# A change to a kernel

A Trainium2 kernel in Tile for eight cores. Each change is traced through the code before it is run; then its result is given, and at the end why.

## The inputs

From the reference program:

~~~python
kernel_name = 'mk_xattn_seq_d2_seqx_r8_d16588'
~~~

The reference program's inputs, by name, type and shape, before any split over the cores:

~~~text
x: bfloat16 [8, 100, 128]
ctx_1024: bfloat16 [8, 1444, 128]
L0_xattn_wq: bfloat16 [128, 1024]
L0_xattn_wk: bfloat16 [128, 1024]
L0_xattn_wv: bfloat16 [128, 1024]
L0_xattn_wo: bfloat16 [1024, 128]
L0_xattn_norm_w: bfloat16 [128]
~~~

## The kernel

This version passes the check below.

~~~python
from concourse import bass, mybir
from concourse.masks import make_identity
BF = mybir.dt.bfloat16
F32 = mybir.dt.float32
ALU = mybir.AluOpType
ACT = mybir.ActivationFunctionType
AX = mybir.AxisListType
ET = mybir.EngineType
NQ, D, NH = 100, 128, 16
NKV = 1444
NT = 12
KT = [122, 122] + [120] * 10
OFF = [sum(KT[:t]) for t in range(NT)]
KW = [128 if t % 4 < 3 and t != 1 or t == NT - 1 else KT[t] for t in range(NT)]
HEADS = [0, 2, 1, 3, *range(4, NH, 2), *range(5, NH, 2)]
GROUPS = [(0, 4), (4, 4), (8, 4), (12, 3)]
LAST = len(GROUPS) - 1
BLOCKS = [(0, 4), (4, 8), (8, 10), (10, 12)]
SHIFT2 = 30.0
def input_shard_spec():
    b = ("core_a", "core_b", "hbm")
    return {
        "x": (b, None, None), "ctx_1024": (b, None, None), "L0_xattn_wv": (None, b), "L0_xattn_wo": (b, None),
    }
def kernel(tc, ins, outs):
    with tc.manual_schedule(engines={ET.PE, ET.Activation, ET.DVE, ET.SP, ET.Pool}):
        body(tc, ins, outs)
def body(tc, ins, outs):
    nc = tc.nc
    x, ctx = ins["x"], ins["ctx_1024"]
    wq, wk, wv, wo = (ins["L0_xattn_" + k] for k in ("wq", "wk", "wv", "wo"))
    nw = ins["L0_xattn_norm_w"]
    out = outs[0]
    v, s, g, pe, sy = nc.vector, nc.scalar, nc.gpsimd, nc.tensor, nc.sync
    with tc.sbuf_pool(name="sb", bufs=1) as sb, tc.sbuf_pool(name="pp", bufs=20) as pp, tc.sbuf_pool(
        name="pl", bufs=2
    ) as pl, tc.psum_pool(name="ps", bufs=4) as ps, tc.psum_pool(name="pc", bufs=2) as pc, tc.psum_pool(
        name="pm", bufs=2
    ) as pm:
        x_sb = sb.tile([NQ, D], BF, name="x_sb")
        nw_sb = sb.tile([D, 1], BF, name="nw_sb")
        wq_sb = sb.tile([D, 256], BF, name="wq_sb")
        wk_sb = sb.tile([D, 256], BF, name="wk_sb")
        wq_my = sb.tile([D, 128], BF, name="wq_my")
        wk_my = sb.tile([D, 128], BF, name="wk_my")
        wv_sb = sb.tile([D, 128], BF, name="wv_sb")
        wo_sb = sb.tile([128, D], BF, name="wo_sb")
        cn = sb.tile([122, NT, D], BF, name="cn")
        ca = sb.tile([122, NT, 132], BF, name="ca")
        c_main = ctx[0, 0:1440, :].rearrange("(p t) d -> p t d", t=NT)
        c_rest = ctx[0, 1440:1444, :].rearrange("(p t) d -> p t d", t=2)
        sy.dma_start(out=x_sb[:], in_=x[0, :, :])
        g.dma_start(out=nw_sb[:], in_=nw[:].unsqueeze(1))
        sy.dma_start(out=wk_sb[:], in_=wk[:, 0:256])
        sy.dma_start(out=wq_sb[:], in_=wq[:, 0:256])
        sy.dma_start(out=cn[0:120, 0:4, :], in_=c_main[:, 0:4, :])
        sy.dma_start(out=cn[120:122, 0:2, :], in_=c_rest)
        sy.dma_start(out=cn[0:120, 4:NT, :], in_=c_main[:, 4:NT, :])
        pid = sy.partition_id()
        sy.dma_start(out=wq_my[:], in_=wq[:, bass.ds(pid * 128, 128)])
        sy.dma_start(out=wk_my[:], in_=wk[:, bass.ds(pid * 128, 128)])
        sy.dma_start(out=wv_sb[:], in_=wv[:, :])
        sy.dma_start(out=wo_sb[:], in_=wo[:, :])
        ones = sb.tile([128, 128], BF, name="ones")
        v.memset(ones[:], 1.0)
        ident = sb.tile([128, 128], BF, name="ident")
        make_identity(nc, ident[:])
        eps = sb.tile([128, 1], F32, name="eps")
        v.memset(eps[:], 1e-6)
        tiny = sb.tile([128, 2], F32, name="tiny")
        s.preload_act_table_set("natural_log_exp_and_others")
        qT = sb.tile([128, 2, NQ], BF, name="qT")
        cT = sb.tile([D, NKV + 8], BF, name="cT")
        v.memset(cT[:, NKV : NKV + 8], 0.0)
        v.memset(ca[:, :, D : D + 1], 1.0)
        rl_all = sb.tile([128, 17], F32, name="rl_all")
        v.memset(rl_all[:], 1.0)
        mine = sb.tile([NQ, D], BF, name="mine")
        identf = sb.tile([128, 128], F32, name="identf")
        g.tensor_copy(identf[:], ident[:])
        def warm(n, w=128):
            d = pc.tile([128, 512], F32, name="c")
            for _ in range(n):
                pe.matmul(d[:, 0:w], lhsT=ones[:, 0:128], rhs=ones[:, 0:w], start=True, stop=True)
        def warm2(n):
            d = pc.tile([128, 512], F32, name="c")
            for _ in range(n):
                pe.matmul(d[:, 0:128], lhsT=ones[:, 0:128], rhs=ones[:, 0:128], start=True, stop=True)
        wqT = sb.tile([128, 2, D], BF, name="wqT")
        wvT = sb.tile([128, 2, D], BF, name="wvT")
        g.memset(wqT[:], 0.0)
        g.memset(wvT[:], 0.0)
        wkT = sb.tile([128, 2, D], BF, name="wkT")
        wkT_my = sb.tile([128, D], BF, name="wkT_my")
        ma_my = sb.tile([128, D], BF, name="ma_my")
        ma = sb.tile([128, 8, D], BF, name="ma")
        mx_my = sb.tile([128, 3 * D], BF, name="mx_my")
        mx = sb.tile([128, 8, 3 * D], BF, name="mx")
        def share(dst, src):
            with tc.collective(replica_groups=[list(range(8))], shared_outs=[dst[:]], sems=1) as cc:
                (recv,) = cc.sems
                cc.remote_dma_broadcast_einops(dst[:], src[:], remote_sem=recv, repeat="R p f -> S p R f")
                cc.wait_inc(recv, 16, acquire=[dst[:]])
        def transpose(pool, tag, src, evacs, k=128):
            t_ps = pool.tile([128, 1024], BF, name=tag)
            pe.transpose(t_ps[:, 0:k], src, ident[0:k, 0:k])
            for f in evacs:
                f(t_ps)
        xsq = sb.tile([NQ, D], F32, name="xsq")
        st = sb.tile([NQ, 4], F32, name="st")
        dg = sb.tile([NQ, 2, NQ], BF, name="dg")
        rb = sb.tile([128, 1, NQ], F32, name="rb")
        xT = sb.tile([D, NQ], BF, name="xT")
        xnT = sb.tile([D, NQ], BF, name="xnT")
        qk = sb.tile([D, NH * NQ], BF, name="qk")
        ctp = {}
        def ctx_evac(b, eng):
            o, w = OFF[b * 4], sum(KT[b * 4 : b * 4 + 4])
            eng(cT[:, o : o + w], ctp[b][:, 0:w])
        def ctx_transpose(b, eng):
            t_ps = pm.tile([128, 1024], BF, name="m")
            o = OFF[b * 4]
            for t in range(b * 4, b * 4 + 4):
                k = KT[t]
                pe.transpose(t_ps[:, OFF[t] - o : OFF[t] - o + k], cn[0:k, t, :], ident[0:k, 0:k])
            ctp[b] = t_ps
            if eng:
                ctx_evac(b, eng)
        qkp = {}
        def qk_evac(p0, n):
            m = n * NQ // 2 if p0 < 8 else 0
            if m:
                v.tensor_copy(qk[:, p0 * NQ : p0 * NQ + m], qkp[p0][:, 0:m])
            s.copy(qk[:, p0 * NQ + m : (p0 + n) * NQ], qkp[p0][:, m : n * NQ])
        def qk_proj(p0, n):
            qkp[p0] = k_ps = pm.tile([128, 512], F32, name="m")
            for p in range(p0, p0 + n):
                h = HEADS[p]
                w = mx[:, h // 2, 0:D] if h % 2 else ma[:, h // 2, :]
                pe.matmul(k_ps[:, (p - p0) * NQ : (p - p0 + 1) * NQ], lhsT=w, rhs=xnT[:], start=True, stop=True)
        vcopy, scopy = v.tensor_copy, s.copy
        warm(16)
        transpose(pm, "m", x_sb[:], [lambda p: v.tensor_scalar(xT[:], p[:, 0:NQ], nw_sb[:], None, op0=ALU.mult)], NQ)
        s.activation(xsq[:], x_sb[:], ACT.Square, accum_out=st[:, 0:1])
        s.activation(st[:, 1:2], st[:, 0:1], ACT.Ln, bias=eps[0:NQ], scale=1.0 / D)
        s.activation(st[:, 2:3], st[:, 1:2], ACT.Exp, scale=-0.5)
        v.tensor_scalar(dg[:, 0, :], ident[0:NQ, 0:NQ], st[:, 2:3], None, op0=ALU.mult)
        v.scalar_tensor_tensor(
            dg[:, 1, :], ident[0:NQ, 0:NQ], st[:, 2:3], dg[:, 0, :], op0=ALU.mult, op1=ALU.subtract
        )
        warm(3)
        t_ps = pm.tile([128, 1024], BF, name="m")
        for j in range(2):
            pe.transpose(t_ps[:, j * D : (j + 1) * D], wk_sb[:, j * D : (j + 1) * D], ident[:])
        s.copy(wkT[:], t_ps[:, 0 : 2 * D].rearrange("p (j d) -> p j d", j=2))
        warm(2)
        q_ps = ps.tile([128, 512], F32, name="s")
        for j in range(2):
            pe.matmul(
                q_ps[:, j * NQ : (j + 1) * NQ], lhsT=wq_sb[:, j * D : (j + 1) * D], rhs=xT[:], start=True, stop=True
            )
        s.copy(qT[:], q_ps[:, 0 : 2 * NQ].rearrange("p (j q) -> p j q", j=2))
        warm(1)
        r_ps = ps.tile([128, 512], F32, name="s")
        pe.matmul(r_ps[:, 0:NQ], lhsT=ones[0:NQ, :], rhs=dg[:, 0, :], start=True, stop=False)
        c_ps = pm.tile([128, 1024], BF, name="m")
        def c_part(t0, eng):
            for t in (t0, t0 + 1):
                pe.transpose(c_ps[:, OFF[t] : OFF[t] + KT[t]], cn[0 : KT[t], t, :], ident[0 : KT[t], 0 : KT[t]])
            o, w = OFF[t0], KT[t0] + KT[t0 + 1]
            eng(cT[:, o : o + w], c_ps[:, o : o + w])
        warm(2)
        pe.matmul(r_ps[:, 0:NQ], lhsT=ones[0:NQ, :], rhs=dg[:, 1, :], start=False, stop=True)
        v.tensor_copy(rb[:, 0, :], r_ps[:, 0:NQ])
        k_ps = [ps.tile([128, 512], F32, name="s"), pc.tile([128, 512], F32, name="c")]
        for j in range(2):
            for a in range(2):
                h = slice(a * 64, a * 64 + 64)
                pe.matmul(k_ps[a][:, j * NQ : (j + 1) * NQ], lhsT=wkT[h, j, :], rhs=qT[h, j, :], start=True, stop=True)
        c_part(0, scopy)
        for j in range(2):
            v.tensor_tensor(
                qk[:, j * 200 : (j + 1) * 200].rearrange("p (t q) -> p t q", t=2),
                k_ps[j][:, 0:200].rearrange("p (t q) -> p t q", t=2), rb[:].to_broadcast([128, 2, NQ]), op=ALU.mult,
            )
        g.tensor_tensor(xnT[:], xT[:], rb[:, 0, :], op=ALU.mult)
        warm(3)
        def pair(lhsT, rhs):
            o_ps = pm.tile([128, 512], F32, name="m")
            for a in range(2):
                pe.matmul(o_ps[:, a * D : (a + 1) * D], lhsT=lhsT[:, a, :], rhs=rhs[:], start=True, stop=True)
            return o_ps
        def by_head(dst):
            return [
                lambda p: v.tensor_copy(dst[0:64, 0, :], p[0:64, 0:128]),
                lambda p: v.tensor_copy(dst[64:128, 1, :], p[64:128, 0:128]),
            ]
        def m_a():
            transpose(pc, "c", wq_my[:], by_head(wqT))
        def m_b():
            transpose(pc, "c", wk_my[:], [lambda p: v.tensor_copy(wkT_my[:], p[:, 0:128])])
        def m_c():
            o_ps = pair(wqT, wkT_my)
            v.tensor_copy(ma_my[:], o_ps[:, 0:D])
            share(ma, ma_my)
            v.tensor_copy(mx_my[:, 0:D], o_ps[:, D : 2 * D])
        sy.dma_start(out=ca[0:120, :, 0:D], in_=c_main)
        sy.dma_start(out=ca[120:122, 0:2, 0:D], in_=c_rest)
        def wvo_a():
            transpose(pm, "m", wv_sb[:], by_head(wvT))
        def wvo_b():
            o_ps = pair(wvT, wo_sb)
            v.tensor_copy(mx_my[:, D : 3 * D], o_ps[:, 0 : 2 * D])
            share(mx, mx_my)
        def wvo(p):
            h = HEADS[p]
            return mx[:, h // 2, (1 + h % 2) * D : (2 + h % 2) * D]
        CT = sb.tile([D, NH * NQ], BF, name="CT")
        xa = sb.tile([NQ, D], F32, name="xa")
        steps = [(gi, t) for gi in range(len(GROUPS)) for t in range(NT)]
        acc, pts, lss, aps = {}, {}, {}, {}
        def score_first():
            w, k = KW[0], KT[0]
            pts[0] = pt = pp.tile([128, 400], BF, name="pt")
            for a in (0, 200):
                sp = ps.tile([128, 512], F32, name="s")
                pe.matmul(sp[0:w, 0:200], lhsT=cT[:, 0:w], rhs=qk[:, a : a + 200], start=True, stop=True)
                s.activation(pt[0:k, a : a + 200], sp[0:k, 0:200], ACT.Exp)
        def score(i):
            if i == 0:
                return score_first()
            gi, t = steps[i]
            q0, n, k = GROUPS[gi][0] * NQ, GROUPS[gi][1] * NQ, KT[t]
            sp = ps.tile([128, 512], F32, name="s")
            w = KW[t]
            pe.matmul(sp[0:w, 0:n], lhsT=cT[:, OFF[t] : OFF[t] + w], rhs=qk[:, q0 : q0 + n], start=True, stop=True)
            pt = pp.tile([128, 400], BF, name="pt")
            s.activation(pt[0:k, 0:n], sp[0:k, 0:n], ACT.Exp)
            pts[i] = pt
        def add(i):
            gi, t = steps[i]
            n, k = GROUPS[gi][1] * NQ, KT[t]
            eng = v if t % 3 or gi == LAST and t == 9 else g
            if t < 3:
                lss[gi, t] = pts[i]
            else:
                ls = lss[gi, t % 3]
                eng.tensor_tensor(ls[0:k, 0:n], ls[0:k, 0:n], pts[i][0:k, 0:n], op=ALU.add)
        def merge(gi, j):
            n, k = GROUPS[gi][1] * NQ, KT[j]
            a, b = lss[gi, 1], lss[gi, j]
            v.tensor_tensor(a[0:k, 0:n], a[0:k, 0:n], b[0:k, 0:n], op=ALU.add)
        def pv(i):
            gi, t = steps[i]
            n, k = GROUPS[gi][1] * NQ, KT[t]
            if t == 0:
                acc[gi] = pc.tile([128, 512], F32, name="c")
            pe.matmul(
                acc[gi][:, 0:n], lhsT=cn[0:k, t, :], rhs=pts[i][0:k, 0:n], start=(t == 0), stop=(t == NT - 1)
            )
        def evac(gi):
            p0, nh = GROUPS[gi]
            v.tensor_copy(CT[:, p0 * NQ : (p0 + nh) * NQ], acc[gi][:, 0 : nh * NQ])
        def l_mm(l_ps, src, k, nh, first, last):
            n = nh * NQ
            for h in range(nh):
                w = min(128, n - h * NQ)
                pe.matmul(
                    l_ps[0:w, h : h + 1], lhsT=src[0:k, h * NQ : h * NQ + w], rhs=ones[0:k, 0:1],
                    start=(first and h == 0), stop=last, skip_group_check=True,
                )
        def sums(gi):
            aps[gi, "l"] = l_ps = pm.tile([128, 512], F32, name="m")
            l_mm(l_ps, lss[gi, 1], 122, GROUPS[gi][1], True, True)
        def recip(gi):
            p0, nh = GROUPS[gi]
            v.reciprocal(rl_all[0:NQ, p0 : p0 + nh], aps[gi, "l"][0:NQ, 0:nh])
        def a_mm(gi, h0, h1):
            p0 = GROUPS[gi][0]
            aps[gi, h0] = pm.tile([128, 512], F32, name="m")
            for h in range(h0, h1):
                pe.matmul(
                    aps[gi, h0][0:NQ, (h - h0) * D : (h - h0 + 1) * D], lhsT=CT[:, (p0 + h) * NQ : (p0 + h + 1) * NQ],
                    rhs=wvo(p0 + h), start=True, stop=True,
                )
        def a_add(gi, h0, h):
            p = GROUPS[gi][0] + h
            v.scalar_tensor_tensor(
                xa[:], aps[gi, h0][0:NQ, (h - h0) * D : (h - h0 + 1) * D], rl_all[0:NQ, p : p + 1], xa[:] if p else x_sb[:],
                op0=ALU.mult, op1=ALU.add,
            )
        LAG = 3
        todo = {
            0: [lambda: c_part(2, vcopy)],
            1: [m_a, lambda: ctx_transpose(1, vcopy)],
            2: [m_b],
            3: [m_c],
            5: [lambda: ctx_transpose(2, vcopy)],
            6: [wvo_a],
            7: [wvo_b],
        }
        for gi in range(1, len(GROUPS)):
            e = gi * NT - (5 if gi > 1 else 4)
            qg = (GROUPS[gi][0], 4)
            todo.setdefault(e, []).append(lambda qg=qg: qk_proj(*qg))
            todo.setdefault(e + 1, []).append(lambda qg=qg: qk_evac(*qg))
        def later(i, f, *a):
            todo.setdefault(i, []).append(lambda: f(*a))
        for gi in range(LAST):
            e = (gi + 1) * NT
            a = e + 6
            later(e + 1, merge, gi, 2)
            later(e + 2, merge, gi, 0)
            for d, f in ((e + 3, evac), (e + 5, sums), (e + 6, recip)):
                later(d, f, gi)
            nh = GROUPS[gi][1]
            for h0, h1 in ((0, 3), (3, nh)) if nh > 4 else ((0, nh),):
                later(a, a_mm, gi, h0, h1)
                for h in range(h0, h1):
                    later(a + 1 + h - h0, a_add, gi, h0, h)
                a += 6
        n_steps = len(steps)
        first_adds = {i: [] for i in range(8)}
        first_adds.update({8: range(0, 5), 9: (5, 6), 10: (7, 8, 9), 11: (10,), 12: (11,)})
        for i in range(n_steps):
            score(i)
            for j in first_adds.get(i, [i - 1]):
                add(j)
            if i >= LAG:
                pv(i - LAG)
            for f in todo.get(i, []):
                f()
        p_last = sb.tile([122, NT * NQ], BF, name="p_last")
        lq = slice((NH - 1) * NQ, NH * NQ)
        def score_last(b):
            t0, t1 = BLOCKS[b]
            sp = ps.tile([128, 512], F32, name="s")
            for t in range(t0, t1):
                pe.matmul(
                    sp[:, (t - t0) * NQ : (t - t0 + 1) * NQ], lhsT=cT[:, OFF[t] : OFF[t] + 128], rhs=qk[:, lq],
                    start=True, stop=True,
                )
            s.activation(p_last[:, t0 * NQ : t1 * NQ], sp[0:122, 0 : (t1 - t0) * NQ], ACT.Exp)
        def pv_last(b):
            for t in range(*BLOCKS[b]):
                k = KT[t]
                pe.matmul(
                    acc_last[:, 0:NQ], lhsT=cn[0:k, t, :], rhs=p_last[0:k, t * NQ : (t + 1) * NQ],
                    start=(t == 0), stop=(t == NT - 1),
                )
        def l_last_mm(b):
            for t in range(*BLOCKS[b]):
                k, w = KT[t], min(128, (NT - t) * NQ)
                pe.matmul(
                    l_last[0:w, 0:1], lhsT=p_last[0:k, t * NQ : t * NQ + w], rhs=ones[0:k, 0:1],
                    start=(t == 0), stop=(t == NT - 1),
                )
        p0, nh = GROUPS[LAST]
        score_last(0)
        add(n_steps - 1)
        pv(n_steps - 3)
        score_last(1)
        pv(n_steps - 2)
        score_last(2)
        pv(n_steps - 1)
        score_last(3)
        merge(LAST, 2)
        merge(LAST, 0)
        acc_last = pc.tile([128, 512], F32, name="c")
        l_last = ps.tile([128, 512], F32, name="s")
        for b in range(len(BLOCKS)):
            pv_last(b)
            if b < 2:
                l_last_mm(b)
        l_last_mm(2)
        l_last_mm(3)
        s.copy(CT[:, lq], acc_last[:, 0:NQ])
        evac(LAST)
        sums(LAST)
        a_mm(LAST, 0, nh)
        recip(LAST)
        v.reciprocal(rl_all[0:NQ, NH - 1 : NH], l_last[0:NQ, 0:1])
        a_sb = sb.tile([NQ, nh + 1, D], BF, name="a_sb")
        for h in range(nh):
            src, rl = aps[LAST, 0][0:NQ, h * D : (h + 1) * D], rl_all[0:NQ, p0 + h : p0 + h + 1]
            v.tensor_scalar(a_sb[:, h, :], src, rl, None, op0=ALU.mult)
        xp_ps = pm.tile([128, 512], F32, name="m")
        pe.matmul(xp_ps[:, 0:NQ], lhsT=xa[:], rhs=identf[0:NQ, 0:NQ], start=True, stop=False)
        a_last = ps.tile([128, 512], F32, name="s")
        pe.matmul(a_last[0:NQ, 0:D], lhsT=CT[:, lq], rhs=wvo(NH - 1), start=True, stop=True)
        s.mul(a_sb[:, nh, :], a_last[0:NQ, 0:D], rl_all[0:NQ, NH - 1 : NH])
        warm2(3)
        for h in range(nh):
            pe.matmul(xp_ps[:, 0:NQ], lhsT=a_sb[:, h, :], rhs=ident[0:NQ, 0:NQ], start=False, stop=False)
        pe.matmul(xp_ps[:, 0:NQ], lhsT=a_sb[:, nh, :], rhs=ident[0:NQ, 0:NQ], start=False, stop=True)
        warm2(4)
        xpT = sb.tile([D, NQ], BF, name="xpT")
        s.copy(xpT[:], xp_ps[:, 0:NQ])
        blocks = [(0, 2), (2, 6), (6, 10), (10, 12)]
        s2 = [ps.tile([128, 512], F32, name="s") for _ in blocks]
        for sp, (t0, t1) in zip(s2, blocks):
            for t in range(t0, t1):
                pe.matmul(
                    sp[:, (t - t0) * NQ : (t - t0 + 1) * NQ], lhsT=cT[:, OFF[t] : OFF[t] + 128], rhs=xpT[:],
                    start=True, stop=True,
                )
        for h in range(nh):
            a_add(LAST, 0, h)
        v.scalar_tensor_tensor(
            xa[:], a_last[0:NQ, 0:D], rl_all[0:NQ, NH - 1 : NH], xa[:], op0=ALU.mult, op1=ALU.add
        )
        p2 = sb.tile([122, NT, NQ], BF, name="p2")
        for sp, (t0, t1) in zip(s2, blocks):
            s.activation(
                p2[:, t0:t1, :], sp[0:122, 0 : (t1 - t0) * NQ].rearrange("p (t q) -> p t q", q=NQ), ACT.Exp,
                bias=-SHIFT2,
            )
        c2 = pc.tile([128, 512], F32, name="c")
        for t in range(NT):
            k = KT[t]
            pe.matmul(c2[0:NQ, 0:129], lhsT=p2[0:k, t, :], rhs=ca[0:k, t, 0:129], start=(t == 0), stop=(t == NT - 1))
        rl2 = rl_all[0:NQ, NH : NH + 1]
        v.reciprocal(rl2, c2[0:NQ, 128:129])
        v.scalar_tensor_tensor(mine[:], c2[0:NQ, 0:D], rl2, xa[:], op0=ALU.mult, op1=ALU.add)
        okt = sb.tile([128, 2, NH + 1], F32, name="okt")
        cnt = sb.tile([128, 1], BF, name="cnt")
        fl = sb.tile([1, 1], F32, name="fl")
        v.tensor_scalar(okt[:, 0, :], rl_all[:], 1e-30, None, op0=ALU.is_gt)
        v.scalar_tensor_tensor(
            okt[:, 1, :], rl_all[:], 1e26, okt[:, 0, :], op0=ALU.is_lt, op1=ALU.mult, accum_out=cnt[:]
        )
        f_ps = pm.tile([128, 512], F32, name="m")
        pe.matmul(f_ps[0:1, 0:1], lhsT=cnt[:], rhs=ones[:, 0:1], start=True, stop=True)
        v.tensor_scalar(fl[:], f_ps[0:1, 0:1], 128.0 * (NH + 1) - 0.5, None, op0=ALU.is_gt)
        H = NQ // 2
        every = sb.tile([H, 8, 2 * D], BF, name="every")
        fe = sb.tile([1, 8, 1], F32, name="fe")
        ov = out[:, :, :].rearrange("r (p t) d -> p r (t d)", t=2)
        parts = [(0, 26), (26, H)]
        with tc.collective(replica_groups=[list(range(8))], shared_outs=[every[:], fe[:]], sems=3) as cc:
            for (a, b), sem in zip(parts, cc.sems):
                cc.remote_dma_broadcast_einops(
                    every[a:b], mine[2 * a : 2 * b, :], remote_sem=sem, repeat="R (p t) f -> S p R (t f)", sizes={"t": 2}
                )
            cc.remote_dma_broadcast_einops(fe[:], fl[:], remote_sem=cc.sems[2], repeat="R p f -> S p R f")
            for (a, b), sem in zip(parts, cc.sems):
                cc.wait_inc(sem, 16, acquire=[every[a:b]])
            cc.wait_inc(cc.sems[2], 16, acquire=[fe[:]])
        for a, b in parts:
            sy.dma_start(out=ov[a:b], in_=every[a:b])
        fs = sb.tile([1, 1], F32, name="fs")
        fi = sb.tile([1, 1], mybir.dt.int32, name="fi")
        v.tensor_reduce(fs[:], fe[:, :, 0], axis=AX.X, op=ALU.add)
        v.tensor_scalar(fi[:], fs[:], 7.5, None, op0=ALU.is_lt)
        bad = nc.values_load(fi[0:1, 0:1], min_val=0, max_val=1)
        def row_softmax(lhs, m, dst):
            sp = [ps.tile([128, 512], F32, name="s") for _ in range(3)]
            w = [sum(KT[b * 4 : b * 4 + 4]) for b in range(3)]
            mx = fbp.tile([128, 8], F32, name="mx")
            p = fbp.tile([128, NKV], BF, name="p")
            pT = fbp.tile([122, NT, 128], BF, name="pT")
            for b in range(3):
                o = OFF[b * 4]
                pe.matmul(sp[b][0:m, 0 : w[b]], lhsT=lhs, rhs=cT[:, o : o + w[b]], start=True, stop=True)
                v.tensor_reduce(mx[0:m, b : b + 1], sp[b][0:m, 0 : w[b]], axis=AX.X, op=ALU.max)
            v.tensor_reduce(mx[0:m, 3:4], mx[0:m, 0:3], axis=AX.X, op=ALU.max)
            v.tensor_scalar(mx[0:m, 3:4], mx[0:m, 3:4], -1.0, None, op0=ALU.mult)
            for b in range(3):
                o = OFF[b * 4]
                s.activation(
                    p[0:m, o : o + w[b]], sp[b][0:m, 0 : w[b]], ACT.Exp, bias=mx[0:m, 3:4],
                    accum_out=mx[0:m, 4 + b : 5 + b],
                )
            v.tensor_reduce(mx[0:m, 7:8], mx[0:m, 4:7], axis=AX.X, op=ALU.add)
            v.reciprocal(mx[0:m, 7:8], mx[0:m, 7:8])
            for b in range(3):
                tp = pm.tile([128, 1024], BF, name="m")
                for t in range(b * 4, b * 4 + 4):
                    o = (t % 4) * 128
                    pe.transpose(tp[0 : KT[t], o : o + m], p[0:m, OFF[t] : OFF[t] + KT[t]], ident[0:m, 0:m])
                for t in range(b * 4, b * 4 + 4):
                    o = (t % 4) * 128
                    v.tensor_copy(pT[0 : KT[t], t, 0:m], tp[0 : KT[t], o : o + m])
            c = pc.tile([128, 512], F32, name="c")
            for t in range(NT):
                k = KT[t]
                pe.matmul(c[0:m, 0:D], lhsT=pT[0:k, t, 0:m], rhs=cn[0:k, t, :], start=(t == 0), stop=(t == NT - 1))
            v.tensor_scalar(dst, c[0:m, 0:D], mx[0:m, 7:8], None, op0=ALU.mult)
        with tc.If(bad != 0):
            with tc.sbuf_pool(name="fb", bufs=2) as fbp:
                with tc.For_i(0, NH * NQ, NQ) as q0:
                    lq = fbp.tile([D, NQ], BF, name="lq")
                    v.tensor_copy(lq[:], qk[:, bass.ds(q0, NQ)])
                    cf = fbp.tile([NQ, D], BF, name="cf")
                    row_softmax(lq[:], NQ, cf[:])
                    tp = pm.tile([128, 1024], BF, name="m")
                    pe.transpose(tp[:, 0:NQ], cf[:], ident[0:NQ, 0:NQ])
                    v.tensor_copy(CT[:, bass.ds(q0, NQ)], tp[:, 0:NQ])
                aT2 = ps.tile([128, 512], F32, name="s")
                a2 = ps.tile([128, 512], F32, name="s")
                for p in range(NH):
                    cq = CT[:, p * NQ : (p + 1) * NQ]
                    pe.matmul(aT2[:, 0:NQ], lhsT=wvo(p), rhs=cq, start=(p == 0), stop=False)
                    pe.matmul(a2[0:NQ, 0:D], lhsT=cq, rhs=wvo(p), start=(p == 0), stop=(p == NH - 1))
                pe.matmul(aT2[:, 0:NQ], lhsT=x_sb[:], rhs=ident[0:NQ, 0:NQ], start=False, stop=True)
                xpT2 = fbp.tile([D, NQ], BF, name="xpT2")
                v.tensor_copy(xpT2[:], aT2[:, 0:NQ])
                xa2 = fbp.tile([NQ, D], F32, name="xa2")
                v.tensor_tensor(xa2[:], a2[0:NQ, 0:D], x_sb[:], op=ALU.add)
                c2f = fbp.tile([NQ, D], F32, name="c2f")
                row_softmax(xpT2[:], NQ, c2f[:])
                fin = fbp.tile([128, D], BF, name="fin")
                v.memset(fin[:], 0.0)
                v.tensor_tensor(fin[0:NQ, :], c2f[:], xa2[:], op=ALU.add)
                ev2 = fbp.tile([128, 8, D], BF, name="ev2")
                with tc.collective(replica_groups=[list(range(8))], shared_outs=[ev2[:]], sems=1) as cc:
                    (recv,) = cc.sems
                    cc.remote_dma_broadcast_einops(ev2[:], fin[:], remote_sem=recv, repeat="R p f -> S p R f")
                    cc.wait_inc(recv, 16, acquire=[ev2[:]])
                sy.dma_start(out=out[:, :, :].rearrange("r q d -> q r d"), in_=ev2[0:NQ, :, :])
~~~

## The check

Each version is built for the chip and then run in the instruction-level simulator with its race detector on. The run must end, and the outputs must be finite and agree with the reference within bounds. A version can fail by a data race, a semaphore race, a deadlock, NaN or inf, wrong values, a read of memory that it has not written, or a refusal by the build. The simulator fills memory that was never written with NaN and refuses most reads of bytes that still belong to an earlier tile. Tile gives a tile its slot at its first write; tiles of one tag take their slots in the order in which the code first writes them, while other ready work may be reordered; a deadlock over slots is found when the kernel is built.

## Change 1, to the kernel above

~~~diff
--- before.py
+++ after.py
@@ -109,7 +109,6 @@
         xsq = sb.tile([NQ, D], F32, name="xsq")
         st = sb.tile([NQ, 4], F32, name="st")
         dg = sb.tile([NQ, 2, NQ], BF, name="dg")
-        rb = sb.tile([128, 1, NQ], F32, name="rb")
         xT = sb.tile([D, NQ], BF, name="xT")
         xnT = sb.tile([D, NQ], BF, name="xnT")
         qk = sb.tile([D, NH * NQ], BF, name="qk")
@@ -169,21 +168,20 @@
                 pe.transpose(c_ps[:, OFF[t] : OFF[t] + KT[t]], cn[0 : KT[t], t, :], ident[0 : KT[t], 0 : KT[t]])
             o, w = OFF[t0], KT[t0] + KT[t0 + 1]
             eng(cT[:, o : o + w], c_ps[:, o : o + w])
-        warm(2)
+        c_part(0, scopy)
+        warm(0)
         pe.matmul(r_ps[:, 0:NQ], lhsT=ones[0:NQ, :], rhs=dg[:, 1, :], start=False, stop=True)
-        v.tensor_copy(rb[:, 0, :], r_ps[:, 0:NQ])
         k_ps = [ps.tile([128, 512], F32, name="s"), pc.tile([128, 512], F32, name="c")]
         for j in range(2):
             for a in range(2):
                 h = slice(a * 64, a * 64 + 64)
                 pe.matmul(k_ps[a][:, j * NQ : (j + 1) * NQ], lhsT=wkT[h, j, :], rhs=qT[h, j, :], start=True, stop=True)
-        c_part(0, scopy)
         for j in range(2):
             v.tensor_tensor(
                 qk[:, j * 200 : (j + 1) * 200].rearrange("p (t q) -> p t q", t=2),
-                k_ps[j][:, 0:200].rearrange("p (t q) -> p t q", t=2), rb[:].to_broadcast([128, 2, NQ]), op=ALU.mult,
+                k_ps[j][:, 0:200].rearrange("p (t q) -> p t q", t=2), r_ps[:, 0:NQ].unsqueeze(1).to_broadcast([128, 2, NQ]), op=ALU.mult,
             )
-        g.tensor_tensor(xnT[:], xT[:], rb[:, 0, :], op=ALU.mult)
+        v.tensor_tensor(xnT[:], xT[:], r_ps[:, 0:NQ], op=ALU.mult)
         warm(3)
         def pair(lhsT, rhs):
             o_ps = pm.tile([128, 512], F32, name="m")
@@ -292,12 +290,12 @@
         LAG = 3
         todo = {
             0: [lambda: c_part(2, vcopy)],
-            1: [m_a, lambda: ctx_transpose(1, vcopy)],
-            2: [m_b],
+            1: [m_a, m_b],
+            2: [lambda: ctx_transpose(1, vcopy)],
             3: [m_c],
             5: [lambda: ctx_transpose(2, vcopy)],
             6: [wvo_a],
-            7: [wvo_b],
+            8: [wvo_b],
         }
         for gi in range(1, len(GROUPS)):
             e = gi * NT - (5 if gi > 1 else 4)
@@ -364,8 +362,7 @@
         score_last(2)
         pv(n_steps - 1)
         score_last(3)
-        merge(LAST, 2)
-        merge(LAST, 0)
+        evac(LAST)
         acc_last = pc.tile([128, 512], F32, name="c")
         l_last = ps.tile([128, 512], F32, name="s")
         for b in range(len(BLOCKS)):
@@ -375,15 +372,19 @@
         l_last_mm(2)
         l_last_mm(3)
         s.copy(CT[:, lq], acc_last[:, 0:NQ])
-        evac(LAST)
-        sums(LAST)
+        l_ps = pm.tile([128, 512], F32, name="m")
+        for j in (0, 1, 2):
+            l_mm(l_ps, lss[LAST, j], KT[j], nh, j == 0, j == 2)
         a_mm(LAST, 0, nh)
-        recip(LAST)
         v.reciprocal(rl_all[0:NQ, NH - 1 : NH], l_last[0:NQ, 0:1])
+        v.reciprocal(rl_all[0:NQ, p0 : p0 + nh], l_ps[0:NQ, 0:nh])
         a_sb = sb.tile([NQ, nh + 1, D], BF, name="a_sb")
-        for h in range(nh):
+        for h in (0, 2, 1):
             src, rl = aps[LAST, 0][0:NQ, h * D : (h + 1) * D], rl_all[0:NQ, p0 + h : p0 + h + 1]
-            v.tensor_scalar(a_sb[:, h, :], src, rl, None, op0=ALU.mult)
+            if h == 2:
+                s.mul(a_sb[:, h, :], src, rl)
+            else:
+                v.tensor_scalar(a_sb[:, h, :], src, rl, None, op0=ALU.mult)
         xp_ps = pm.tile([128, 512], F32, name="m")
         pe.matmul(xp_ps[:, 0:NQ], lhsT=xa[:], rhs=identf[0:NQ, 0:NQ], start=True, stop=False)
         a_last = ps.tile([128, 512], F32, name="s")
~~~

### Trace

1. Hunks in order.
 - Hunk 1 drops the SBUF tile `rb`.
 - Hunk 2 moves `c_part(0, scopy)` ahead of the second `r_ps` matmul, turns `warm(2)` into `warm(0)`, and drops the copy `r_ps` to `rb`. The two `qk` multiplies now take `r_ps[:, 0:NQ].unsqueeze(1).to_broadcast(...)`. The `xnT` multiply moves from `g` to `v` and reads `r_ps`.
 - Hunk 3 puts `m_b` at step 1, `ctx_transpose(1)` at step 2 and `wvo_b` at step 8.
 - Hunk 4 replaces the two last merges with `evac(LAST)`.
 - Hunk 5 sums the last group's three partial sums on PE into a new `l_ps` (pool `pm`, tag `m`), reorders the reciprocals, and puts head 2 of `a_sb` on ScalarE.

2. Removed name `rb`. Its readers were the two `qk` multiplies and the `xnT` multiply, and all three are rewritten. No later line names `rb`, so no name dangles.

3. `c_part(0)` moved earlier. It writes `c_ps` columns 0..244 from `cn[0:122, 0, :]` and `cn[0:122, 1, :]`, filled by the loads of `cn[0:120, 0:4, :]` and `cn[120:122, 0:2, :]`. Does it disturb the open `r_ps` group? `r_ps` is in pool `ps` and `c_ps` in `pm`, so they are in different banks. A transpose clears bits only in its own bank, so the `dg[:, 1, :]` matmul with `start=False` still adds. In `pm`, with two slots, the x transpose, `t_ps` and `c_ps` come in that order, and the first is free after `xT`. That holds.

4. `warm(0)` calls `pc.tile` and runs zero matmuls. With no first write the tile takes no slot, and nothing waits on it.

5. The `qk` multiplies, for j = 0 and j = 1. Output: `qk[:, j*200:(j+1)*200]`, bf16 in SBUF. First input: `k_ps[j][:, 0:200]`, where `k_ps` is `[ps.tile(...), pc.tile(...)]`, so it is PSUM for both j. Second input: `r_ps[:, 0:NQ]` with a broadcast step, and `r_ps = ps.tile(...)` is PSUM too. The shapes agree at [128, 2, 100].
 Is the operand pair legal on VectorE? The Trainium skill's page "PSUM — Partial Sum Buffer" says a VectorE instruction may take at most one tensor input from PSUM, and that the chip reads the second as zeros without an error. Its exceptions are pointer scalars and certain match-instruction pairs. `r_ps[:, 0:NQ]` is a full tensor operand of `tensor_tensor`, so neither applies. Previously the copy `v.tensor_copy(rb[:, 0, :], r_ps[:, 0:NQ])` put that operand in SBUF, and the diff deletes it.

6. Consequence if the instruction were executed as the chip does. `qk[:, 0:400]` would be k × 0 = 0, so every score of group 0 is 0, every exp is 1, and heads 0, 2, 1, 3 average the context uniformly. The row sums would be 1444 and the reciprocal about 7e-4, inside the bounds 1e-30 and 1e26, so the flag stays good and the fallback is skipped. That would be finite and wrong. A builder that checks operand rules would refuse the instruction before this. The printed lines do not show which layer enforces the rule.

7. `v.tensor_tensor(xnT[:], xT[:], r_ps[:, 0:NQ])`: `xT` is SBUF and only `r_ps` is PSUM. That is legal on VectorE, and the move off GpSimd was needed because GpSimd has no PSUM access. `r_ps` holds its slot in `ps` until this read. Tag `s` then carries `q_ps`, `r_ps`, `k_ps[0]` and the score tiles over four slots, and the read does not depend on any of the later ones.

8. Schedule changes.
 - Step 1: `m_a` and `m_b` use tag `c` before `acc[0]` is first written by `pv(0)` at i = 3.
 - Step 2: `ctx_transpose(1)` writes `cT` for t = 4..7 before `score(4)`. Before that, t = 2 reads columns 244..372, and `c_part(2)` at step 0 fills 244..484. At t = 3 the width is `KT[3]` = 120, ending at 484.
 - Step 3: `m_c` reads `wqT` and `wkT_my`, both traced at step 1.
 - Step 8: `wvo_b` comes before `qk_proj(4, 4)`, since the latter is appended to the list. Positions 4..7 are heads 4, 6, 8, 10, all even, so `ma` alone is read. The first use of `mx` for values is `a_mm(0, ...)` at step 18.
 No read precedes its writer.

9. `evac(LAST)` now follows `pv(n_steps - 1)`, the matmul with t = 11 and `stop=True`. It writes `CT` columns 1200..1500; `s.copy` writes 1500..1600. These are disjoint.

10. `l_ps` accumulation, n = 300.
 - j = 0, h = 0: w = 128, `start=True`, clears the bank over four quadrants. h = 1 (w = 128) and h = 2 (w = 100, also four quadrants) find clear bits and overwrite columns 1 and 2.
 - j = 1, all heads: `start=False`, adds.
 - j = 2: 120 rows, adds, stop.
 The rows of `lss[3, 0..2]` are 122, 122, 120, as the exps wrote them. The adds for t = 9, 10 and 11 precede in the code: `add(n_steps - 1)` is t = 11. The unmerged sums therefore total correctly.

11. Slots of tag `m` at the end: `l_ps`, `aps[LAST, 0]`, `xp_ps`, `f_ps`. `xp_ps` takes the `l_ps` slot after the reciprocal, and `f_ps` takes the slot of `aps[LAST, 0]` after `a_add`, or of `xp_ps` after `xpT`. No read of `l_ps` waits on `xp_ps`, so no cycle appears.

12. `s.mul(a_sb[:, 2, :], src, rl)`: ScalarE reads PSUM with a [100, 1] pointer scale from `rl_all`, which the reciprocal has written. VectorE reads the same bank for heads 0 and 1, and Tile serializes same-bank pairs of two engines. No collision remains.

13. Weighing. Every hunk closes except the two `qk` multiplies, which give VectorE two PSUM tensor inputs on every schedule. That is an operand rule and is visible when the instruction is built, so a refusal by the build is forecast first. Zeros in group 0, hence wrong values, are the second possibility; a simulator that reads both operands would let it pass.

Verdict before the run: the build refuses it (chance of passing: 14 in 100).

### Result

The version was refused by the build.

~~~text
AssertionError: tensor_tensor: in0 and in1 cannot both be in PSUM; an instruction reads at most one non-scalar input from PSUM (copy one to SBUF first)
~~~

## Trying a fix

Step 5 found this fault: the message's tensor_tensor is the `qk` multiply, in0 being `k_ps[j]` and in1 the broadcast `r_ps`. Restoring `rb` and its copy puts in1 in SBUF for both j; the `xnT` multiply has one PSUM input and stays.

~~~diff
--- before.py
+++ after.py
@@ -110,4 +110,5 @@
         st = sb.tile([NQ, 4], F32, name="st")
         dg = sb.tile([NQ, 2, NQ], BF, name="dg")
+        rb = sb.tile([128, 1, NQ], F32, name="rb")
         xT = sb.tile([D, NQ], BF, name="xT")
         xnT = sb.tile([D, NQ], BF, name="xnT")
@@ -172,4 +173,5 @@
         warm(0)
         pe.matmul(r_ps[:, 0:NQ], lhsT=ones[0:NQ, :], rhs=dg[:, 1, :], start=False, stop=True)
+        v.tensor_copy(rb[:, 0, :], r_ps[:, 0:NQ])
         k_ps = [ps.tile([128, 512], F32, name="s"), pc.tile([128, 512], F32, name="c")]
         for j in range(2):
@@ -180,5 +182,5 @@
             v.tensor_tensor(
                 qk[:, j * 200 : (j + 1) * 200].rearrange("p (t q) -> p t q", t=2),
-                k_ps[j][:, 0:200].rearrange("p (t q) -> p t q", t=2), r_ps[:, 0:NQ].unsqueeze(1).to_broadcast([128, 2, NQ]), op=ALU.mult,
+                k_ps[j][:, 0:200].rearrange("p (t q) -> p t q", t=2), rb[:].to_broadcast([128, 2, NQ]), op=ALU.mult,
             )
         v.tensor_tensor(xnT[:], xT[:], r_ps[:, 0:NQ], op=ALU.mult)
~~~

Each `qk` multiply now reads one PSUM and one SBUF tensor, as in the passing kernel, and the copy follows the closing `r_ps` matmul. `rb` adds 400 bytes per partition, which the passing kernel also held. The remaining risk is a fault hidden by the refusal: the empty tile of `warm(0)`, the moved steps or the three-part `l_ps` group. The slot order and the sums recount cleanly, so a pass is likely. Chance of passing: 88 in 100.

The patched version passed the check.

The run confirms that the patched version builds and passes the whole check, the unmerged sums, the moved steps and the empty `warm(0)` tile included, though no run tested any of these alone; it was not run on a chip. The patch cures the fault. It gives up the removal of `rb` and its copy, which again stands between `r_ps` and the `qk` multiplies. No other printed VectorE line takes two PSUM tensors.

## Why change 1 failed

The deciding rule is VectorE's limit of one non-scalar input from PSUM. The build's message states it, and the Trainium skill's page "PSUM — Partial Sum Buffer" gives the same limit. A broadcast view alters the access pattern, not the memory, so it does not lift the limit. Before the change, `v.tensor_copy(rb[:, 0, :], r_ps[:, 0:NQ])` protected both multiplies by placing their scale in SBUF.

On a chip. The build refuses this version, so no program exists and nothing reaches a chip.

The trace in hindsight. Step 5 decided it: it put both inputs in PSUM, ruled out the pointer-scalar and match-pair exceptions, and named the deleted copy.

The recounts agree: `OFF[2]` is 244, `qk_proj(4, 4)` falls at step 8, `a_mm(0, ...)` at step 18, and the last group's columns are 1200..1500. Step 6 left open which layer enforces the rule; the message settles that the build does. The averaged-context outcome in step 6 was not run. The trace named no second fault, and none showed in the patched version, which keeps every other part of the change, the `xnT` multiply on VectorE from `r_ps` included.

To carry over. When a change removes an SBUF copy of a matmul result and feeds the PSUM tile straight into a VectorE instruction with two tensor inputs, such as `tensor_tensor` or `scalar_tensor_tensor`, look up the pool of the other tensor input: only one may be in PSUM, broadcast views included. A per-partition pointer scalar does not count.
